# A change to a kernel

A Trainium2 kernel in raw Bass. Each change is traced through the code before it is run; then its result is given, and at the end why.

## The inputs

From the reference program:

~~~python
kernel_name = 'mk_decoder_postln_d1_seqx_r4_3ec612'
~~~

The reference program's inputs, by name, type and shape:

~~~text
x: float32 [8, 256, 256]
ctx_1024: float32 [8, 256, 256]
L0_attn_w_qkv: float32 [256, 768]
L0_attn_b_qkv: float32 [768]
L0_attn_w_proj: float32 [256, 256]
L0_attn_b_proj: float32 [256]
L0_xattn_Wq: float32 [256, 256]
L0_xattn_Wk: float32 [256, 256]
L0_xattn_Wv: float32 [256, 256]
L0_xattn_gru_wih: float32 [768, 256]
L0_xattn_gru_whh: float32 [768, 256]
L0_xattn_gru_bih: float32 [768]
L0_xattn_gru_bhh: float32 [768]
L0_xattn_slot_norm_w: float32 [256]
L0_xattn_input_norm_w: float32 [256]
L0_ffn_expert_sel: float32 [16, 256]
L0_ffn_keys: float32 [16, 256, 64]
L0_ffn_values: float32 [16, 64, 256]
L0_ffn_route_scale: float32 [1]
~~~

## The kernel

This version passes the check below. Parts that the changes do not touch are left out, as marked.

~~~python
from contextlib import ExitStack
import concourse.bass as bass
from concourse import mybir
F32, F32R, BF16 = mybir.dt.float32, mybir.dt.float32r, mybir.dt.bfloat16
ALU = mybir.AluOpType
ACT = mybir.ActivationFunctionType
AX = mybir.AxisListType
B, T, D = 8, 256, 256
P = 128
H, DH = 16, 16
NT = T // P
NC = D // P
G3 = 3 * D
NE, EH, TOPK = 16, 64, 4
NH = NE * EH // P
ITERS = 3
PAIRS = B // 2
LN_EPS, RMS_EPS = 1e-5, 1e-6
MASKED = -1e30
HI, LO = 0, 1
PASSES = ((HI, HI), (HI, LO), (LO, HI))
HI_FIRST = ((HI, HI), (LO, HI), (HI, LO))
UNITS = 2 * ITERS
QUADS = 4 * B
LEAD = 4
TAIL = 8
HIDDEN = 6
K_ROWS = 2 * 3 * DH
CROSS_LINKS = UNITS * 2 + 2 * 2
EXPERT_LINKS = 2 * 11
EXPERT_LINKS_BEFORE = 9
def due(per, i, k, back=0, step=1):
    return (i * per + (1 - back) * per + k) * step
def pair_of(quad, c):
    return 2 * (quad % 4) + c
def after(engine, signal, count):
    if count > 0:
        engine.wait_ge(signal, count)
def decoder_layer(nc, x, xT, ctx, w_qkv, w_proj, wq, wk, wv, wihT, whhT, eselT, keys, values, cols, lines, out):
    stack = ExitStack()
    with stack:
        def sb(name, shape, dt=F32, where=stack):
            return where.enter_context(nc.sbuf_tensor(name, shape, dt))
        def sem(name):
            return stack.enter_context(nc.semaphore(name))
        events = []
        passed = sem("passed")
        def event(name, per, step=1):
            events.append((sem(name), per * step))
            return events[-1][0]
# ... lines 51 to 136 left out
        q_rows = nc.dram_tensor("q_rows", (B, 8, 48, NC * T), F32, kind="Internal").ap()
        k_rows = nc.dram_tensor("k_rows", (B, 8, 48, NC * T), F32, kind="Internal").ap()
# ... lines 139 to 147 left out
        logT = sb("logT", [NE, 2, T])
        x2T_hl = sb("x2T_hl", [P, 2, 2, NC, T], F32R)
        sv = ExitStack()
        spread32 = sb("spread32", [P, NH, P], where=sv)
        sv.close()
        values_hl = sb("values_hl", [P, 2, NH, D], F32R)
        x2 = sb("x2", [P, B * NT, D])
        keys_hl = sb("keys_hl", [P, 2, NC, NE * EH], F32R)
        prb = sb("prb", [P, NT, 24])
        prbx = sb("prbx", [P, NT, 24])
        top8 = sb("top8", [P, NT, 8])
        gate = sb("gate", [P, NT, NE])
        gsum = sb("gsum", [P, NT])
        ginv = sb("ginv", [P, NT])
        gateT_hl = sb("gateT_hl", [P, 2, T], F32R)
        spread = sb("spread", [P, NH, P], F32R)
        st = ExitStack()
        st_ihT = sb("st_ihT", [P, NC, G3], where=st)
        st.close()
        s2 = ExitStack()
        hidden = sb("hidden", [P, NC, T], where=s2)
        s_max = sb("s_max", [P, 2, NT], where=s2)
        s_sum = sb("s_sum", [P, 2, NT], where=s2)
        s_inv = sb("s_inv", [P, 2, NT], where=s2)
        tot = sb("tot", [P, T], where=s2)
        inv_tot = sb("inv_tot", [P, T], where=s2)
        cand = sb("cand", [P, NC, T], where=s2)
        diff = sb("diff", [P, NC, T], where=s2)
        stats2 = sb("stats2", [P, 2 * NT, 6], where=s2)
        mv2 = sb("mv2", [P, 2 * NT, 2], where=s2)
        std2 = sb("std2", [P, 2, 2, NT], where=s2)
        s2.close()
        bank = [stack.enter_context(nc.psum_tensor(f"bank{n}", [P, 512], F32)) for n in range(8)]
        def halves(b):
            return bank[b][:, :].rearrange("p (a n) -> p a n", a=2)
        w_in = [sem(f"w_in{n}") for n in range(9)]
        consts = sem("consts")
        prep_mm = sem("prep_mm")
        prep_act = sem("prep_act")
        prep_pool = sem("prep_pool")
        prep_dve = sem("prep_dve")
        ffn_in, ffn_hi, ffn_lo = sem("ffn_in"), sem("ffn_hi"), sem("ffn_lo")
        x_arr = [sem(f"x_arr{j}") for j in range(2)]
        xT_arr, xT_hi, xT_lo = sem("xT_arr"), sem("xT_hi"), sem("xT_lo")
        xr_ok = sem("xr_ok")
        q_mm, q_hi, q_lo = sem("q_mm"), sem("q_hi"), sem("q_lo")
        k_mm, k_hi, k_lo = sem("k_mm"), sem("k_hi"), sem("k_lo")
        v_mm, v_ok = sem("v_mm"), sem("v_ok")
        xT_first = [sem(f"xT_first{b}") for b in range(2)]
        spot_in, spot_ok = sem("spot_in"), sem("spot_ok")
        set_mm, set_q, set_k = sem("set_mm"), sem("set_q"), sem("set_k")
        rows_out = [sem(f"rows_out{b}") for b in range(2)]
        ops_in = [[sem(f"ops_in{b}{h}") for h in range(2)] for b in range(2)]
        n_mm, max_ok = sem("n_mm"), sem("max_ok")
        neg_mm, neg_ok = sem("neg_mm"), sem("neg_ok")
        neg_in = [sem(f"neg_in{h}") for h in range(2)]
        t_mm, exp_ok, sel_ok, pv_mm = sem("t_mm"), sem("exp_ok"), sem("sel_ok"), sem("pv_mm")
        a_ok, yT_mm, inv_ok, yn_ok = sem("a_ok"), sem("yT_mm"), sem("inv_ok"), sem("yn_ok")
        y_mm, y_hi, y_lo = sem("y_mm"), sem("y_hi"), sem("y_lo")
        pr_mm, u1_ok = sem("pr_mm"), sem("u1_ok")
        ln1, var1, rstd1, x1_ok = sem("ln1"), sem("var1"), sem("rstd1"), sem("x1_ok")
        x1T_mm, x1T_ok = sem("x1T_mm"), sem("x1T_ok")
        c_arr = [event(f"c_arr{j}", 1, 16) for j in range(2)]
        c_sq, c_mean, c_rstd, c_kept = event("c_sq", 2), event("c_mean", 2), event("c_rstd", 2), event("c_kept", 1)
        cT_mm, cT_hi, cT_lo = event("cT_mm", 2), event("cT_hi", 2), event("cT_lo", 2)
        kT_mm, kT_hi, kT_lo = event("kT_mm", 2), event("kT_hi", 2), event("kT_lo", 2)
        vg_mm, vg_hi, vg_lo = event("vg_mm", 6), event("vg_hi", 6), event("vg_lo", 6)
        sl_ok, sl_hi, sl_lo = event("sl_ok", UNITS), event("sl_hi", UNITS), event("sl_lo", UNITS)
        sq_ok, sq_sum = event("sq_ok", UNITS), event("sq_sum", UNITS)
        ss_mm, ms_ok, rs_ok = event("ss_mm", UNITS), event("ms_ok", UNITS), event("rs_ok", UNITS)
        rb_mm, rb_ok = event("rb_mm", UNITS), event("rb_ok", UNITS)
        sc_mm, sc_ok = event("sc_mm", UNITS), event("sc_ok", UNITS)
        smax_ok, e_ok, z_ok = event("smax_ok", UNITS), event("e_ok", UNITS), event("z_ok", UNITS)
        si_ok, sh_ok = event("si_ok", UNITS), event("sh_ok", UNITS)
        tt_mm, tt_ok, it_ok = event("tt_mm", UNITS), event("tt_ok", UNITS), event("it_ok", UNITS)
        at_ok, at_hi, at_lo = event("at_ok", UNITS), event("at_hi", UNITS), event("at_lo", UNITS)
        r_mm, z_mm, hn_mm, xn_mm = (event(n, UNITS) for n in ("r_mm", "z_mm", "hn_mm", "xn_mm"))
        r_ok, zt_ok, g_ok, np_ok, n_ok, hb_ok = (event(n, UNITS) for n in ("r_ok", "zt_ok", "g_ok", "np_ok", "n_ok", "hb_ok"))
        uu_ok, uT_mm = event("uu_ok", 2), event("uT_mm", 2)
        var2, rstd2, x2_ok = event("var2", 2), event("rstd2", 2), event("x2_ok", 2)
        xf_ok = event("xf_ok", 2)
        tT_mm, tT_hi, tT_lo = event("tT_mm", 2), event("tT_hi", 2), event("tT_lo", 2)
        lg_mm, lg_ok, lT_mm, lx_ok = event("lg_mm", 2), event("lg_ok", 2), event("lT_mm", 2), event("lx_ok", 2)
        gt_ok, gT_mm, gT_hi, gT_lo = event("gt_ok", 2), event("gT_mm", 2), event("gT_hi", 2), event("gT_lo", 2)
        h_mm, h_relu, gb_mm = event("h_mm", 8), event("h_relu", 8), event("gb_mm", 8)
        h_ok, h_hi, h_lo = event("h_ok", 8), event("h_hi", 8), event("h_lo", 8)
        o_mm, u3_ok = event("o_mm", 2), event("u3_ok", 2)
        var3, rstd3, y_ok = event("var3", 2), event("rstd3", 2), event("y_ok", 2)
        stored = [event(f"stored{j}", 1, 16) for j in range(2)]
        cross_chain, expert_chain, last_chain = sem("cross_chain"), sem("expert_chain"), sem("last_chain")
        links = [0]
        def next_link():
            links[0] += 1
            return links[0]
        BESIDE = {(0, 0): [("neg", 4, 1), ("k", 2, 2)], (0, 1): [("k", 2, 3)], (1, 1): [("yT", 2, -1)],
                  (2, 0): [("neg", 4, 2), ("v", 2, 2)], (2, 1): [("y", 2, -1)],
                  (3, 0): [("x1T", 2, -2)], (3, 1): [("pr", 2, -1)],
                  (4, 0): [("neg", 4, 3), ("v", 2, 3)], (5, 1): [("yT", 2, 0)],
                  (6, 0): [("neg", 4, 4), ("q", 2, 4)], (6, 1): [("y", 2, 0)],
                  (7, 0): [("x1T", 2, -1), ("q", 2, 5)], (7, 1): [("pr", 2, 0)]}
        BOUNDS = {"neg": (0, 16), "k": (2, 8), "q": (2, 8), "v": (2, 8), "yT": (0, 8), "y": (0, 8), "pr": (0, 8), "x1T": (0, 8)}
        QUADS_AND_TAIL = range(-LEAD, QUADS + TAIL)
        FIRST_BESIDE = {(-4, 0): [("v", 0), ("v", 1)], (-1, 2): [("w", 0)], (0, 2): [("w", 1)], (1, 0): [("w", 2)],
                        (1, 2): [("w", 3)], (2, 2): [("w", 4)]}
        def beside(quad, third):
            period, place = divmod(quad, 8)
            work = list(FIRST_BESIDE.get((quad, third), ()))
            for name, per, first in BESIDE.get((place, third), ()):
                low, high = BOUNDS[name]
                if low <= per * period + first < high:
                    work.append((name, per * period + first))
            return work
        W_READ = (12, 13, 14, 15, 16)
        BESIDE_BANK, BESIDE_FREE = {}, {}
        turn, freed = 0, {6: None, 7: None}
        for quad in QUADS_AND_TAIL:
            for third in range(3):
                for name, n in beside(quad, third):
                    turn += turn % 2 == 0 and (name, n) == ("x1T", B - 1)
                    for part in range(2 if name == "yT" else 1):
                        b = 6 + turn % 2
                        BESIDE_BANK[name, n, part], BESIDE_FREE[name, n, part] = b, freed[b]
                        freed[b] = {"neg": (neg_ok, n + 1), "k": (k_lo, n + 1), "q": (q_lo, n + 1), "v": (v_ok, n + 1), "w": (prep_dve, W_READ[n] if name == "w" else 0),
                                    "yT": (yn_ok, 2 * n + part + 1), "y": (y_lo, n + 1), "pr": (u1_ok, n + 1),
                                    "x1T": (x1T_ok, n + 1)}[name]
                        turn += 1
        VALUE_BLOCKS = [(c, blocks) for c in range(NC) for blocks in (slice(0, 4 * P), slice(4 * P, G3))]
        def set_bank(s, use):
            return 2 + (3 * s + use) % 4
        def context(j):
            cT, kT, *vg = ((0, 1, 3, 2, 0), (1, 0, 3, 6, 7))[j]
            jobs = [(("cT", j), cT, cT_lo, 2, 2 + j + 1), (("kT", j), kT, kT_lo, 2, 2 + j + 1)]
            return jobs + [(("vg", 3 * j + g), vg[g], vg_lo, 6, 6 + 3 * j + g + 1) for g in range(3)]
        def front(u):
            return [(("ss", u), MEANS_BANK[u], ms_ok, UNITS, u + 1), (("sc", u), 3, sc_ok, UNITS, u + 1), (("rb", u), 1, rb_ok, UNITS, u + 1)]
        def mid(u):
            return [(("tt", u), 2, tt_ok, UNITS, u + 1), (("r", u), 4, r_ok, UNITS, u + 1), (("z", u), 5, zt_ok, UNITS, u + 1),
                    (("hn", u), 6, hb_ok, UNITS, u + 1)]
        def back(u):
            return [(("xn", u), 7, np_ok, UNITS, u + 1)]
        MEANS_BANK = [0] * (UNITS + 1) + [1]
        jobs2 = []
        for u in range(UNITS):
            jobs2 += (front(u + 1) if 0 < u < UNITS - 1 else front(u + 1)[1:]) + back(u)
            jobs2 += context(0)[:1] if u == 4 else []
            jobs2 += mid(u + 1) if u + 1 < UNITS else []
            jobs2 += front(UNITS)[:1] + context(0)[1:] + context(1)[:1] if u == 4 else []
        jobs2 += context(1)[1:2] + mid(UNITS)[:1] + context(1)[2:] + [(("uT", 0), 2, x2_ok, 2, 1)] + front(UNITS + 1)[:1]
        jobs2 += mid(UNITS)[1:] + [(("uT", 1), 0, x2_ok, 2, 2)]
        BANK2 = {job[0]: job[1] for job in jobs2}
        FIRST_BANK = {("cT", 0): (0, max_ok, 3 * QUADS), ("kT", 0): (1, max_ok, 3 * QUADS),
                      ("vg", 0): (0, cT_lo, due(2, -1, 3)), ("vg", 1): (1, kT_lo, due(2, -1, 3)),
                      ("vg", 2): (0, vg_lo, due(6, -1, 7)), ("cT", 1): (1, vg_lo, due(6, -1, 8)),
                      ("kT", 1): (0, vg_lo, due(6, -1, 9)), ("vg", 3): (1, cT_lo, due(2, -1, 4)),
                      ("vg", 4): (1, vg_lo, due(6, -1, 10)), ("vg", 5): (0, kT_lo, due(2, -1, 4)),
                      ("ss", UNITS): (2, exp_ok, 3 * QUADS), ("sc", UNITS): (3, exp_ok, 3 * QUADS),
                      ("rb", UNITS): (2, ms_ok, due(UNITS, -1, UNITS + 1)),
                      ("ss", UNITS + 1): (2, rb_ok, due(UNITS, -1, UNITS + 1)), ("tt", UNITS): (2, ms_ok, due(UNITS, -1, UNITS + 2)),
                      ("r", UNITS): (4, a_ok, 2 * B - 1), ("z", UNITS): (5, a_ok, 2 * B), ("hn", UNITS): (6, x1T_ok, B - 1)}
        def context_bank(key, first):
            return FIRST_BANK[key][0] if first else BANK2[key]
        EXPERT_ORDER = [("gb", 0), ("gb", 1), ("gT", 1), ("h", 4), ("gb", 2), ("h", 5), ("gb", 3), ("tT", 0),
                        ("h", 6), ("gb", 4), ("h", 7), ("gb", 5), ("tT", 1), ("gb", 6), ("lg", 0), ("gb", 7),
                        ("half", 0), ("lT", 0), ("o", 0), ("lg", 1), ("half", 1), ("gT", 0), ("o", 1), ("lT", 1),
                        ("h", 0), ("h", 1), ("h", 2), ("h", 3)]
        FIRST_ORDER = [("gb", 0), ("gb", 1), ("h", 4), ("h", 5), ("gb", 2), ("h", 6), ("gb", 3), ("gT", 1), ("h", 7), ("gb", 4), ("tT", 0)] + EXPERT_ORDER[11:]
        AHEAD = (("tT", 0), ("tT", 1), ("lg", 0), ("lT", 0), ("lg", 1), ("gT", 0), ("lT", 1), ("h", 0), ("h", 1), ("h", 2), ("h", 3))
        FIRST_TEXT = (1, 3)
        LAST_TEXT = (0, 2)
        jobs3 = []
        for name, n in EXPERT_ORDER:
            b, signal, per = {"tT": (n, tT_lo, 2), "lg": (n, lg_ok, 2), "lT": (n, lx_ok, 2), "gT": (n, gT_lo, 2),
                              "h": (4 + n % 2, h_relu, 8), "gb": (6 + n % 2, h_ok, 8), "half": (2 + n, u3_ok, 2), "o": (2 + n, u3_ok, 2)}[name]
            jobs3.append(((name, n), b, signal, per, n + 1 + (per if (name, n) in AHEAD else 0)))
        def bank_free(jobs, i, key, final=False):
            at = [job[0] for job in jobs].index(key)
            b = jobs[at][1]
            before = [job for job in jobs[:at] if job[1] == b and not (final and job[4] > job[3])]
            last = [job for job in jobs if job[1] == b][-1]
            _, _, signal, per, k = before[-1] if before else last
            return b, signal, due(per, i, k, back=0 if before else 1)
        def split3(pe, dst, left, right, first, last):
            for n, (a, b) in enumerate(PASSES):
                mm = pe.matmul(dst, left(a), right(b), start=first and n == 0, stop=last and n == 2,
                               skip_group_check=True)
            return mm
        def transpose4(pe, b, src):
            for c in range(2):
                for t in range(2):
                    mm = pe.transpose(halves(b)[:, c, t * P:(t + 1) * P], src(t, c), ident[:, :])
            return mm
        VG_ROWS = (((0, 2, 0),), ((0, 1, 0), (1, 1, 1)), ((0, 2, 1),))
        def f32(ap):
            return ap.bitcast(F32)
        block = stack.enter_context(nc.Block())
        @block.sync
        def _(sp):
            def rows(w, n):
                return w.rearrange("(c p) n -> p c n", p=P)
            def load_x(n):
                after(sp, u1_ok, n - 1)
                sp.dma_start(x_in[:, n % 2, :, :], x[n, :, :].rearrange("(t p) d -> p t d", p=P)).then_inc(x_arr[n % 2], 16)
            def load_xT(pair):
                after(sp, xT_lo, 2 * pair)
                sp.dma_start(xT_in[:, :, :], rows(xT[pair, :, :], NC)).then_inc(xT_arr, 16)
            def rows_of(mem, n):
                return mem[n, :, :, :].rearrange("s (a d) w -> s d a w", a=3)
            def write_q(pair, b):
                sp.wait_ge(q_lo, 2 * pair + 2)
                dst = rows_of(q_rows, 2 * pair + b)
                hi = f32(q_hl[:, HI, b, :, :]).rearrange("p c t -> p (c t)")
                for part in range(2):
                    sp.dma_start(dst[:, :, part, :], hi).then_inc(rows_out[b], 16)
                sp.dma_start(dst[:, :, 2, :], f32(q_hl[:, LO, b, :, :]).rearrange("p c t -> p (c t)")).then_inc(rows_out[b], 16)
            def write_k(pair, b):
                sp.wait_ge(k_lo, 2 * pair + 2)
                dst = rows_of(k_rows, 2 * pair + b)
                hi = f32(k_hl[:, HI, b, :, :]).rearrange("p c t -> p (c t)")
                for part in range(0, 3, 2):
                    sp.dma_start(dst[:, :, part, :], hi).then_inc(rows_out[b], 16)
                sp.dma_start(dst[:, :, 1, :], f32(k_hl[:, LO, b, :, :]).rearrange("p c t -> p (c t)")).then_inc(rows_out[b], 16)
            def operands(n, half):
                sp.wait_ge(rows_out[n % 2], 16 * 6 * ((n + 1) // 2))
                after(sp, t_mm, 3 * (4 * (n - 2) + 2 * half + 2))
                pairs = slice(4 * half, 4 * half + 4)
                for e in range(2):
                    sp.dma_start(f32(q_op[48 * e:48 * e + 48, n % 2, e, pairs, :]).rearrange("p q t -> p (q t)"),
                                 q_rows[n, :, :, :].rearrange("(s e) r w -> e r s w", e=2)[e, :, 2 * half:2 * half + 2, :]
                                 ).then_inc(ops_in[n % 2][half], 16)
                sp.dma_start(f32(k_op[0:K_ROWS, n % 2, pairs, :]).rearrange("p q t -> p (q t)"),
                             k_rows[n, :, :, :].rearrange("(s e) r w -> (e r) s w", e=2)[:, 2 * half:2 * half + 2, :]
                             ).then_inc(ops_in[n % 2][half], 16)
            def maxima(hh):
                n, half = hh // 2, hh % 2
                sp.wait_ge(neg_ok, hh + 1)
                for e in range(2):
                    sp.dma_start(f32(q_op[K_ROWS:K_ROWS + 1, n % 2, e, 4 * half:4 * half + 4, :]),
                                 f32(negT[4 * e:4 * e + 4, hh % 2, :])).then_inc(neg_in[hh % 2], 16)
            sp.dma_start(cols_sb[:, :], cols).then_inc(w_in[0], 16)
            sp.dma_start(st_qkv[:, 0, :, :], rows(w_qkv[0, :, :], NC)).then_inc(w_in[1], 16)
            sp.dma_start(xT_in[:, :, 0:T], rows(xT[0, :, :], NC)[:, :, 0:T]).then_inc(xT_first[0], 16)
            sp.dma_start(st_qkv[:, 1, :, :], rows(w_qkv[1, :, :], NC)).then_inc(w_in[2], 16)
            sp.dma_start(xT_in[:, :, T:], rows(xT[0, :, :], NC)[:, :, T:]).then_inc(xT_first[1], 16)
            sp.dma_start(st_qkv[:, 2, :, :], rows(w_qkv[2, :, :], NC)).then_inc(w_in[3], 16)
            sp.dma_start(st_wk[:, :, :], rows(wk, NC)).then_inc(w_in[5], 16)
            sp.dma_start(st_wq[:, :, :], rows(wq, NC)).then_inc(w_in[5], 16)
            sp.dma_start(lines_sb[:, :, :], lines.rearrange("p (a n) -> p a n", a=2)).then_inc(w_in[4], 16)
            sp.dma_start(st_wv[:, :, :], rows(wv, NC)).then_inc(w_in[6], 16)
            sp.dma_start(st_ihT[:, :, :], rows(wihT, NC)).then_inc(w_in[6], 16)
            sp.dma_start(st_hhT[:, :, :], rows(whhT, NC)).then_inc(w_in[7], 16)
            sp.dma_start(st_proj[:, :, :], rows(w_proj, NC)).then_inc(w_in[8], 16)
            sp.dma_start(st_esel[:, :, :], rows(eselT, NC)).then_inc(w_in[8], 16)
            load_xT(1)
            write_q(0, 1)
            write_k(0, 1)
            load_x(0)
            load_x(1)
            for quad in QUADS_AND_TAIL:
                period, place = divmod(quad, 8)
                if 0 <= quad < QUADS - 8:
                    for signal, count in events[quad::QUADS - 8]:
                        sp.sem_inc(signal, count)
                if quad == QUADS - 10:
                    for j in range(2):
                        sp.dma_start(c_in[:, j, :, :], ctx[j, :, :].rearrange("(t p) d -> p t d", p=P)).then_inc(c_arr[j], 16)
                if place == 0:
                    if 1 <= 2 * period + 1 < B:
                        operands(2 * period + 1, 1)
                    if 1 <= period + 1 < PAIRS:
                        write_q(period + 1, 0)
                    if 2 <= 2 * period < B:
                        load_x(2 * period)
                elif place == 1 and 1 <= period + 1 < PAIRS:
                    write_k(period + 1, 0)
                elif place == 2 and 2 <= 2 * period + 2 < B:
                    operands(2 * period + 2, 0)
                    write_q(period + 1, 1)
                elif place == 3 and 1 <= period + 1 < PAIRS:
                    write_k(period + 1, 1)
                elif place == 4:
                    if 2 <= 2 * period + 2 < B:
                        operands(2 * period + 2, 1)
                    if 2 <= 2 * period + 1 < B:
                        load_x(2 * period + 1)
                elif place == 6:
                    if 1 <= 2 * period + 3 < B:
                        after(sp, consts, 14 if period == -1 else 0)
                        operands(2 * period + 3, 0)
                    if 2 <= period + 3 < PAIRS:
                        load_xT(period + 3)
                if quad % 2 == 0 and 0 <= quad // 2 + 1 < 2 * B:
                    maxima(quad // 2 + 1)
            sp.wait_ge(x1T_ok, B)
            def load_context(i):
                for j in range(2):
                    sp.wait_ge(cT_mm, due(2, i, j + 1, back=1))
                    sp.sem_inc(passed, 1)
                    sp.wait_ge(c_sq, due(2, i, j + 1, back=1))
                    sp.sem_inc(passed, 1)
                    sp.dma_start(c_in[:, j, :, :], ctx[i * 2 + j, :, :].rearrange("(t p) d -> p t d", p=P)).then_inc(c_arr[j], 16)
            sp.dma_start(st_keys[:, :, :], rows(keys, NC)).then_inc(ffn_in, 16)
            sp.dma_start(st_values[:, :, :], rows(values, NH)).then_inc(ffn_in, 16)
            with sp.Fori(1, PAIRS) as i:
                load_context(i)
            with sp.Fori(0, PAIRS) as i:
                for j in range(2):
                    sp.wait_ge(y_ok, due(2, i, j + 1))
                    sp.sem_inc(passed, 1)
                    sp.dma_start(out[i * 2 + j, :, :].rearrange("(t p) d -> p t d", p=P), y_out[:, j, :, :]).then_inc(stored[j], 16)
            for j in range(2):
                sp.wait_ge(stored[j], 16 * (PAIRS + 1))
        @block.gpsimd
        def _(pool):
            pool.memset(mean_col[:, :], 1.0 / D).then_inc(consts, 1)
            pool.memset(ident[:, :], 0.0).then_inc(consts, 1)
            pool.memset(mask32[:, :], 0.0).then_inc(consts, 1)
            pool.wait_ge(consts, 3)
            pool.affine_select(out=ident[:, :], in_=ident[:, :], compare_op=ALU.not_equal, fill=1.0,
                               base=0, pattern=[[-1, P]], channel_multiplier=1).then_inc(consts, 1)
            pool.affine_select(out=mask32[:, :], in_=mask32[:, :], compare_op=ALU.is_ge, fill=MASKED,
                               base=0, pattern=[[-1, P]], channel_multiplier=1).then_inc(consts, 1)
            pool.wait_ge(consts, 5)
            pool.tensor_copy(ident16[:, :], ident[:, :]).then_inc(consts, 1)
            for e in range(4):
                pool.tensor_copy(mask16[:, e, :], mask32[:, :]).then_inc(consts, 1)
            pool.memset(half_neg[:, :], -0.5).then_inc(consts, 1)
            pool.memset(f32(spot[:, :, :]), 0.0).then_inc(consts, 1)
            pool.wait_ge(consts, 12)
            pool.wait_ge(spot_in, 1)
            def rows_of_part(kind, e, part):
                at = 3 * DH * e + DH * part
                pool.tensor_copy(spot[:, kind, at:at + DH], spot_col[:, e, :]).then_inc(spot_ok, 1)
# ... lines 480 to 496 left out
            def rstd(i, var, ev, std, k, slot):
                pool.wait_ge(var, due(2, i, k))
                pool.tensor_tensor(std[:, 1, :], std[:, 0, :], half_neg[:, :], ALU.pow).then_inc(ev, 1)
            def text_lo(piece):
                pool.wait_ge(xT_hi, piece + 1)
                pool.tensor_tensor(xT_hl[:, LO, piece % 2, :], xT_in[:, piece % 2, :], f32(xT_hl[:, HI, piece % 2, :]),
                                   ALU.subtract).then_inc(xT_lo, 1)
# ... lines 504 to 508 left out
            def causal(tile, quad, third):
                pool.wait_ge(exp_ok, 3 * quad + third + 1)
                pool.affine_select(out=tile, in_=tile, compare_op=ALU.is_ge, fill=0.0, base=0,
                                   pattern=[[0, 4], [1, P]], channel_multiplier=-1).then_inc(sel_ok, 1)
            def inverse_std(n):
                pool.wait_ge(var1, n + 1)
                pool.tensor_tensor(std1[:, n % 2, 1, :], std1[:, n % 2, 0, :], half_neg[:, :], ALU.pow).then_inc(rstd1, 1)
            def context_scale(r):
                for j in range(2):
                    pool.wait_ge(c_mean, due(2, r, 2 + j + 1))
                    pool.tensor_tensor(c_rs[:, j, :], c_ms[:, j, :], half_neg[:, :], ALU.pow).then_inc(c_rstd, 1)
            def add_squares(i, u):
                pool.wait_ge(sq_ok, due(UNITS, i, u + 1))
                pool.tensor_tensor(sq[:, 0, :], sq[:, 0, :], sq[:, 1, :], ALU.add).then_inc(sq_sum, 1)
            def next_slots_lo(i, j):
                pool.wait_ge(sl_hi, due(UNITS, i, UNITS + j + 1))
                pool.tensor_tensor(slots_hl[:, j, LO, :, :], x1T[:, :, bass.ds((i + 1) * (2 * T) + j * T, T)],
                                   f32(slots_hl[:, j, HI, :, :]), ALU.subtract).then_inc(sl_lo, 1)
            def slot_norm(i, u):
                j = u % 2
                pool.wait_ge(ms_ok, due(UNITS, i, u + 1))
                pool.tensor_tensor(s_rs[:, j, :], s_ms[:, j, :], half_neg[:, :], ALU.pow).then_inc(rs_ok, 1)
# ... lines 531 to 614 left out
            def experts(i, first=False):
                for j in range(2):
                    for g in range(4):
                        n = 4 * j + g
                        pool.wait_ge(h_hi, due(8, i, n + 1))
                        pool.tensor_tensor(hid_hl[:, j, LO, 2 * g:2 * g + 2, :], hid[:, n % HIDDEN, :, :],
                                           f32(hid_hl[:, j, HI, 2 * g:2 * g + 2, :]), ALU.subtract).then_inc(h_lo, 1)
                        if first and n == 4:
                            rstd(PAIRS - 1, var2, rstd2, std2[:, 1], 2, 1)
                for j in range(2):
                    rstd(i, var3, rstd3, std3, j + 1, j)
# ... lines 626 to 629 left out
        def _(act):
            def copy(dst, src, **kw):
                return act.activation(dst, src, ACT.Copy, **kw)
# ... lines 633 to 647 left out
            def queries_hi(n, b):
                operand_hi(n, q_mm, q_hl, bq_col[:, n % 2:n % 2 + 1], q_hi, b)
            def keys_hi(n, b):
                operand_hi(n, k_mm, k_hl, bq_col[:, NC + n % 2:NC + n % 2 + 1], k_hi, b)
            def first_text_hi(batch):
                act.wait_ge(xT_first[batch], 16)
                copy(xT_hl[:, HI, :, batch * T:(batch + 1) * T], xT_in[:, :, batch * T:(batch + 1) * T]).then_inc(xT_hi, 1)
# ... lines 655 to 659 left out
            def set_queries(s):
                for e in range(2):
                    act.wait_ge(set_mm, 3 * s + e + 1)
                    copy(q_op[0:K_ROWS, 0, e, 2 * s:2 * s + 2, :], halves(set_bank(s, e))[0:K_ROWS, :, :]).then_inc(set_q, 1)
            def maxima_out(hh):
                act.wait_ge(neg_mm, hh + 1)
                after(act, neg_in[hh % 2], 32 * (hh // 2))
                copy(negT[:, hh % 2, :], bank[BESIDE_BANK["neg", hh, 0]][0:8, 0:T]).then_inc(neg_ok, 1)
            def exps(quad, third):
# ... lines 669 to 671 left out
                act.activation(dst, bank[2 + (3 * quad + third) % 2][:, :].rearrange("p (h n) -> p h n", h=4 if third == 2 else 2),
                               ACT.Exp).then_inc(exp_ok, 1)
            def heads_out(n, half):
                act.wait_ge(pv_mm, 4 * n + 2 * half + 2)
                after(act, yT_mm, 2 * n)
                copy(a_sb[:, half, :], bank[4 + half][:, :]).then_inc(a_ok, 1)
            def heads_hi(n):
                act.wait_ge(y_mm, n + 1)
                after(act, pr_mm, n)
                copy(y_hl[:, HI, :, :], halves(BESIDE_BANK["y", n, 0])).then_inc(y_hi, 1)
            def text_out(n):
                act.wait_ge(x1T_mm, n + 1)
                copy(x1T[:, :, n * T:(n + 1) * T], halves(BESIDE_BANK["x1T", n, 0])).then_inc(x1T_ok, 1)
# ... lines 685 to 689 left out
            def context_text_hi(r, j, first=False):
                act.wait_ge(cT_mm, due(2, r, 2 + j + 1))
                act.wait_ge(vg_mm, due(6, r, 6 + 3 * j))
                copy(cT_hl[:, HI, :, :], halves(context_bank(("cT", j), first))).then_inc(cT_hi, 1)
# ... lines 694 to 707 left out
            def context_hi(r, j):
                context_keys_hi(r, j)
                for g in range(3):
                    context_values_hi(r, j, g)
# ... lines 712 to 717 left out
            def next_text(i, j):
                return x1T[:, :, bass.ds((i + 1) * (2 * T) + j * T, T)]
# ... lines 720 to 727 left out
            def scale(i, u, b=1):
                act.wait_ge(rb_mm, due(UNITS, i, u + 1))
                copy(rs_bc[:, u % 2, :], bank[b][:, 0:T]).then_inc(rb_ok, 1)
# ... lines 731 to 859 left out
            def cross(i, last=False):
# ... lines 861 to 884 left out
                for u in range(UNITS):
# ... lines 886 to 899 left out
                    if last and u < 4:
                        part, staged = ((keys_hl, st_keys), (values_hl, st_values))[u // 2]
                        half = slice(u % 2 * (NC if u < 2 else NH) // 2, (u % 2 + 1) * (NC if u < 2 else NH) // 2)
                        act.wait_ge(ffn_in, 32)
                        act.wait_ge(consts, 25)
                        copy(part[:, HI, half, :], staged[:, half, :]).then_inc(ffn_hi, 1)
                    if u < 4:
                        hidden_out(i, u + 1)
# ... lines 908 to 948 left out
            def experts(i, last, first=False):
                def hidden_hi(n):
                    j, g = n // 4, n % 4
                    act.wait_ge(h_ok, due(8, i, n + 1))
                    act.wait_ge(o_mm, due(2, i, j + 1, back=1))
                    copy(hid_hl[:, j, HI, 2 * g:2 * g + 2, :], hid[:, n % HIDDEN, :, :]).then_inc(h_hi, 1)
                hidden_hi(0)
                if not first:
                    gates_hi(i, 1, 1)
                hidden_hi(1)
                relu(i, 4)
                if not first:
                    hidden_hi(2)
                relu(i, 5)
                if first:
                    gates_hi(0, 1, FIRST_TEXT[1])
                    hidden_hi(2)
                hidden_hi(3)
                relu(i, 6)
                if not (last or first):
                    expert_text_hi(i + 1, 0, 0)
                hidden_hi(4)
                relu(i, 7)
                if first:
                    expert_text_hi(i + 1, 0, 0)
                hidden_hi(5)
                hidden_hi(6)
                hidden_hi(7)
                if not last:
                    expert_text_hi(i + 1, 1, 1)
                    exp_logits(i + 1, 0, 0)
                    gates_hi(i + 1, 0, 0)
                    exp_logits(i + 1, 1, 1)
                    for n in range(4):
                        relu(i + 1, n)
# ... lines 984 to 996 left out
            def sub_hi(dst, src, hi):
                return dve.tensor_tensor(dst, src, f32(hi), ALU.subtract)
# ... lines 999 to 1003 left out
            def text_lo(piece):
                dve.wait_ge(xT_hi, piece + 1)
                sub_hi(xT_hl[:, LO, piece % 2, :], xT_in[:, piece % 2, :], xT_hl[:, HI, piece % 2, :]).then_inc(xT_lo, 1)
# ... lines 1007 to 1016 left out
            def set_keys(s):
                dve.wait_ge(set_mm, 3 * s + 3)
                dve.tensor_copy(k_op[0:K_ROWS, 0, 2 * s:2 * s + 2, :], halves(set_bank(s, 2))[0:K_ROWS, :, :]).then_inc(set_k, 1)
# ... lines 1020 to 1023 left out
            def queries_lo(n, b):
                operand_lo(n, q_hl, bq_col[:, n % 2:n % 2 + 1], q_hi, q_lo, b)
            def keys_lo(n, b):
                operand_lo(n, k_hl, bq_col[:, NC + n % 2:NC + n % 2 + 1], k_hi, k_lo, b)
# ... lines 1028 to 1059 left out
            def heads_lo(n):
                dve.wait_ge(y_hi, n + 1)
                sub_hi(y_hl[:, LO, :, :], halves(BESIDE_BANK["y", n, 0]), y_hl[:, HI, :, :]).then_inc(y_lo, 1)
# ... lines 1063 to 1088 left out
            def context_text_lo(r, j, first=False):
                dve.wait_ge(cT_hi, due(2, r, 2 + j + 1))
                sub_hi(cT_hl[:, LO, :, :], halves(context_bank(("cT", j), first)), cT_hl[:, HI, :, :]).then_inc(cT_lo, 1)
# ... lines 1092 to 1148 left out
            def keep_scale(i):
                dve.wait_ge(c_rstd, due(2, i, 2 + 2))
                dve.tensor_copy(c_now[:, :, :], c_rs[:, :, :]).then_inc(c_kept, 1)
# ... lines 1152 to 1284 left out
            def layer_norm(i, chain, per, src, stats, mv, std, var, rstd, k, result, ok):
                moments(i, chain, per, src, stats, mv, std, var)
                normal(i, src, mv, std, rstd, k, result, ok)
# ... lines 1288 to 1292 left out
            def expert_text_lo(i, j, b):
                dve.wait_ge(tT_hi, due(2, i, j + 1))
                sub_hi(x2T_hl[:, j, LO, :, :], halves(b), x2T_hl[:, j, HI, :, :]).then_inc(tT_lo, 1)
            def logits(i, j, b):
                dve.wait_ge(lg_mm, due(2, i, j + 1))
                dve.tensor_copy(logT[:, j, :], bank[b][0:NE, 0:T]).then_inc(lg_ok, 1)
            def route(i, r, j):
                def linked():
                    dve.wait_ge(expert_chain, i * EXPERT_LINKS + next_link())
# ... lines 1302 to 1330 left out
            def gates_lo(i, j, b):
                dve.wait_ge(gT_hi, due(2, i, j + 1))
                sub_hi(gateT_hl[32:32 + NE, j, :], bank[b][0:NE, 0:T], gateT_hl[0:NE, j, :]).then_inc(gT_lo, 1)
# ... lines 1334 to 1384 left out
                def norm(j):
                    normal(i, lambda t: halves(BANK2["uT", j])[:, t, :], mv2[:, j * NT:(j + 1) * NT], std2[:, j], rstd2, j + 1,
                           lambda t: x2[:, bass.ds(i * (2 * NT) + j * NT + t, 1), :], x2_ok)
# ... lines 1388 to 1443 left out
            def last_norm(j):
                normal(PAIRS - 1, lambda t: halves(LAST_TEXT[j])[:, t, :], mv2[:, j * NT:(j + 1) * NT], std2[:, j], rstd2, j + 1,
                       lambda t: x2[:, 2 * NT * (PAIRS - 1) + j * NT + t, :], x2_ok)
            def text(i, j):
                dve.wait_ge(tT_mm, due(2, i, j + 1, back=1))
                dve.sem_inc(passed, 1)
                dve.tensor_copy(x2f[:, j, :, :], x2[:, bass.ds(i * (2 * NT) + j * NT, NT), :]).then_inc(xf_ok, 1)
            def experts(i, last, first=False):
                links[0] = EXPERT_LINKS_BEFORE * (1 if first else 2)
                def gated(n):
                    dve.wait_ge(h_relu, due(8, i, n + 1))
                    dve.wait_ge(gb_mm, due(8, i, n + 1))
                    dve.tensor_tensor(hid[:, n % HIDDEN, :, :], halves(6 + n % 2), hid[:, n % HIDDEN, :, :], ALU.mult).then_inc(h_ok, 1)
                gated(0)
                if not first:
                    gates_lo(i, 1, 1)
                gated(1)
                if first:
                    route(0, 0, 1)
                elif not last:
                    text(i + 1, 0)
                gated(2)
                if first:
                    last_norm(0)
                    gates_lo(0, 1, FIRST_TEXT[1])
                elif not last:
                    text(i + 1, 1)
                gated(3)
                if first:
                    text(1, 0)
                    text(1, 1)
                gated(4)
                if first:
                    last_moments(1)
                elif not last:
                    expert_text_lo(i + 1, 0, 0)
                gated(5)
                if first:
                    expert_text_lo(i + 1, 0, 0)
                gated(6)
                if first:
                    last_norm(1)
                gated(7)
                if not last:
                    logits(i + 1, 0, 0)
                    expert_text_lo(i + 1, 1, 1)
                    route(i, i + 1, 0)
                    logits(i + 1, 1, 1)
                for j in range(2):
                    if j and not last:
                        gates_lo(i + 1, 0, 0)
                    dve.wait_ge(o_mm, due(2, i, j + 1))
                    dve.wait_ge(y_ok, due(2, i, 1 if j else 2, back=1 - j))
                    dve.tensor_tensor(u3[:, :, :], halves(2 + j), x2[:, bass.ds(i * (2 * NT) + j * NT, NT), :], ALU.add).then_inc(u3_ok, 1)
                    dve.wait_ge(u3_ok, due(2, i, j + 1))
                    dve.wait_ge(stored[j], due(1, i, 1, back=1, step=16))
                    moments(i, expert_chain, EXPERT_LINKS, lambda t: u3[:, t, :], stats3, mv3, std3, var3)
                    if j and not last:
                        route(i, i + 1, 1)
                    normal(i, lambda t: u3[:, t, :], mv3, std3, rstd3, j + 1, lambda t: y_out[:, j, t, :], y_ok)
                assert last or links[0] == 2 * EXPERT_LINKS_BEFORE + EXPERT_LINKS
# ... lines 1505 to 1509 left out
        def _(pe):
# ... lines 1511 to 1634 left out
            def context_values_of(r, j, g, first=False):
                b = free_bank(r, ("vg", 3 * j + g), first)
                for half in range(2):
                    t, blk = divmod(2 * g + half, 3)
                    for c in range(NC):
                        mm = split3(pe, halves(b)[:, half, :], lambda a: cT_hl[:, a, c, t * P:(t + 1) * P],
                                    lambda a: v_w_hl[:, a, c, blk * D:(blk + 1) * D], c == 0, c == 1)
                mm.then_inc(vg_mm, 1)
            def context_values(r, j):
                for g in range(3):
                    context_values_of(r, j, g)
# ... lines 1646 to 1723 left out
                                    lambda a: xT_hl[:, a, c, batch * T:(batch + 1) * T], c == 0, c == 1)
                mm.then_inc((q_mm, k_mm)[which], 1)
            def set_rows(s):
                if s == 0:
                    pe.wait_ge(spot_ok, 12)
                    pe.wait_ge(q_lo, 1)
                    pe.wait_ge(k_lo, 1)
                for use in range(3):
                    fill = 3 * s + use
                    b = set_bank(s, use)
                    if fill == 3:
                        pe.wait_ge(q_lo, 2)
                    elif fill > 3 and (fill - 4) % 3 == 2:
                        pe.wait_ge(set_k, (fill - 4) // 3 + 1)
                    elif fill > 3:
                        pe.wait_ge(set_q, 2 * ((fill - 4) // 3) + (fill - 4) % 3 + 1)
                    rows = slice(32 * s, 32 * s + 32)
                    hl, high, low = (q_hl, use, 2 + use) if use < 2 else (k_hl, 4, 5)
                    pe.matmul(bank[b][0:K_ROWS, :], spot[rows, high, :], hl[rows, HI, 0, :, :], start=True, stop=False)
                    pe.matmul(bank[b][0:K_ROWS, :], spot[rows, low, :], hl[rows, LO, 0, :, :], start=False, stop=True
                              ).then_inc(set_mm, 1)
            def context_weights(n, b):
                if n == 0:
                    pe.wait_ge(w_in[5], 32)
                    for c in range(NC):
                        for o in range(NC):
                            mm = pe.matmul(halves(b)[:, c, :], st_wk[:, o, c * P:(c + 1) * P], st_wq[:, o, :], start=o == 0, stop=o == 1)
                else:
                    pe.wait_ge(w_in[6], 32)
                    c, blocks = VALUE_BLOCKS[n - 1]
                    for o in range(NC):
                        mm = pe.matmul(bank[b][:, 0:blocks.stop - blocks.start], st_wv[:, o, c * P:(c + 1) * P], st_ihT[:, o, blocks],
                                       start=o == 0, stop=o == 1)
                mm.then_inc(prep_mm, 1)
            pe.wait_ge(prep_dve, 2)
            pe.wait_ge(xT_lo, 1)
            project_first(4, 0, 0)
            pe.wait_ge(prep_dve, 3)
            project_first(6, 0, 1)
            pe.wait_ge(xT_lo, 2)
            project_first(5, 1, 0)
            set_rows(0)
            project_first(7, 1, 1)
            for s in range(1, 4):
                set_rows(s)
            pe.wait_ge(prep_dve, 4)
            pe.wait_ge(k_lo, 2)
            pe.wait_ge(consts, 19)
            for quad in QUADS_AND_TAIL:
                for third in range(3):
                    if quad + LEAD < QUADS:
                        natural(quad + LEAD, third)
                    if 0 <= quad < QUADS:
                        turned(quad, third)
                    if third == 2 and 0 <= quad - 1 < QUADS:
                        heads(quad - 1)
                    for name, n in beside(quad, third):
                        work_beside(name, n)
                first_context(quad)
            def text_logits(i, j, b):
                pe.wait_ge(tT_lo, due(2, i, j + 1))
                for c in range(NC):
                    mm = split3(pe, bank[b][0:NE, 0:T], lambda a: eselT_hl[:, a, c, :], lambda a: x2T_hl[:, j, a, c, :], c == 0, c == 1)
                mm.then_inc(lg_mm, 1)
            def turned_logits(i, j, b):
                pe.wait_ge(lg_ok, due(2, i, j + 1))
                pe.sem_inc(passed, 1)
                for t in range(NT):
                    mm = pe.transpose(bank[b][:, t * NE:(t + 1) * NE], logT[:, j, t * P:(t + 1) * P], ident[0:NE, 0:NE])
                mm.then_inc(lT_mm, 1)
            def turned_gates(i, j, b):
                pe.wait_ge(gt_ok, due(2, i, j + 1))
                for t in range(NT):
                    mm = pe.transpose(bank[b][0:NE, t * P:(t + 1) * P], gate[:, t, :], ident[:, :])
                mm.then_inc(gT_mm, 1)
            def keys_of(n, b):
                j, g = n // 4, n % 4
                for half in range(2):
                    m = 2 * g + half
                    for c in range(NC):
                        mm = split3(pe, halves(b)[:, half, :], lambda a: keys_hl[:, a, c, m * P:(m + 1) * P],
                                    lambda a: x2T_hl[:, j, a, c, :], c == 0, c == 1)
                mm.then_inc(h_mm, 1)
            def cross(i, last=False):
                def inputs(u):
                    j = u % 2
                    pe.wait_ge(at_hi, due(UNITS, i, u + 1))
                    pe.wait_ge(vg_lo, due(6, i, 3 * j + 3))
                    for n, b, ev in ((0, 4, r_mm), (2, 7, xn_mm), (1, 5, z_mm)):
                        if n == 2:
                            b, read, count = bank_free(jobs2, i, ("xn", u))
                            pe.wait_ge(read, count)
                        for a, (v_part, at_part) in enumerate(HI_FIRST):
                            if n == 0 and at_part == LO:
                                pe.wait_ge(at_lo, due(UNITS, i, u + 1))
                            for m in range(NC):
                                for t in range(NT):
                                    r, q = divmod(n * D + m * P, D)
                                    mm = pe.matmul(halves(b)[:, m, :], vg_hl[:, j, v_part, 3 * t + r, q:q + P], attn_hl[:, j, at_part, t, :],
                                                   start=n == 2 and a + m + t == 0, stop=True, skip_group_check=True)
                        mm.then_inc(ev, 1)
                def text(j):
                    if last:
                        b, read, count = LAST_TEXT[j], (ms_ok, tt_ok)[j], due(UNITS, i, UNITS)
                    else:
                        b, read, count = bank_free(jobs2, i, ("uT", j))
                    pe.wait_ge(read, count)
                    pe.wait_ge(uu_ok, due(2, i, j + 1))
                    transpose4(pe, b, lambda c, t: slots[:, j, c, t * P:(t + 1) * P]).then_inc(uT_mm, 1)
                for u in range(UNITS):
                    if 0 < u < UNITS - 1:
                        mean_squares(i, u + 1)
                    if u + 1 < UNITS or not last:
                        scores(i, u + 1)
                        scales(i, u + 1)
                    inputs(u)
                    if u == 4 and not last:
                        context_text(i, 0)
                    if u + 1 < UNITS:
                        state(i, u + 1, ("r",))
                        totals(i, u + 1)
                        state(i, u + 1, ("z", "hn"))
                    if u == 4 and last:
                        pe.wait_ge(consts, 25)
                        pe.wait_ge(rb_ok, due(UNITS, i, UNITS))
                        pe.wait_ge(sc_ok, due(UNITS, i, UNITS))
                        for j in range(2):
                            transpose4(pe, FIRST_TEXT[j], lambda t, c: x2[:, j * NT + t, c * P:(c + 1) * P]).then_inc(tT_mm, 1)
                        text(0)
                    if u == 4 and not last:
                        mean_squares(i, UNITS)
                        context_keys(i, 0)
                        context_values(i, 0)
                        context_text(i, 1)
                if not last:
                    context_keys(i, 1)
                    totals(i, UNITS)
                    context_values(i, 1)
                    text(0)
                    mean_squares(i, UNITS + 1)
                    state(i, UNITS)
                if last:
                    pe.wait_ge(ffn_lo, 8)
                    text_logits(0, 0, FIRST_TEXT[0])
                    text_logits(0, 1, FIRST_TEXT[1])
                    pe.wait_ge(r_ok, due(UNITS, i, UNITS))
                    keys_of(0, 4)
                    turned_logits(0, 0, FIRST_TEXT[0])
                    turned_logits(0, 1, FIRST_TEXT[1])
                    pe.wait_ge(zt_ok, due(UNITS, i, UNITS))
                    keys_of(1, 5)
                    for n in (2, 3):
                        pe.wait_ge(h_relu, due(8, 0, n - 1))
                        keys_of(n, 4 + n % 2)
                    pe.wait_ge(lx_ok, due(2, 0, 1))
                    turned_gates(0, 0, FIRST_TEXT[0])
                    text(1)
                else:
                    text(1)
            with pe.Fori(0, PAIRS - 1) as i:
                cross(i)
            cross(PAIRS - 1, last=True)
            def text(j):
                transpose4(pe, j, lambda t, c: x2f[:, j, t, c * P:(c + 1) * P]).then_inc(tT_mm, 1)
            def experts(i, last, first=False):
                for name, n in FIRST_ORDER if first else EXPERT_ORDER:
                    ahead = (name, n) in AHEAD
                    if ahead and last:
                        continue
                    if first and (name, n) == ("gT", 1):
                        pe.wait_ge(lx_ok, due(2, 0, 2))
                        turned_gates(0, 1, FIRST_TEXT[1])
                        continue
                    if first and (name, n) in (("tT", 0), ("half", 0)):
                        pe.wait_ge(x2_ok, due(2, PAIRS - 1, 1 if name == "tT" else 2))
                    b, read, count = bank_free(jobs3, i, (name, n), last)
                    if name != "o":
                        pe.wait_ge(read, count)
                    j = n // 4 if name in ("h", "gb") else n
                    g = n % 4
                    r = i + 1 if ahead else i
                    if name == "tT":
                        pe.wait_ge(xf_ok, due(2, i, j + 1))
                        text(j)
                    elif name == "lg":
                        text_logits(r, j, b)
                    elif name == "lT":
                        turned_logits(r, j, b)
                    elif name == "gT":
                        turned_gates(r, j, b)
                    elif name == "h":
                        keys_of(n, b)
                    elif name == "gb":
                        pe.wait_ge(gT_lo, due(2, i, j + 1))
                        for half in range(2):
                            mm = pe.matmul(halves(b)[:, half, :], spread[:, 2 * g + half, :], gateT_hl[:, j, :], start=True, stop=True)
                        mm.then_inc(gb_mm, 1)
                    else:
                        t = 1 if name == "o" else 0
                        pe.wait_ge(h_lo, due(8, i, 4 * j + 4))
                        for m in range(NH):
                            mm = split3(pe, halves(b)[:, t, :], lambda a: hid_hl[:, j, a, m, t * P:(t + 1) * P],
                                        lambda a: values_hl[:, a, m, :], m == 0, m == NH - 1)
                        if name == "o":
                            mm.then_inc(o_mm, 1)
            experts(0, False, True)
            with pe.Fori(1, PAIRS - 1) as i:
                experts(i, False)
            experts(PAIRS - 1, True)
def laid_out(inputs):
    import numpy as _np
    def of(name):
        return _np.asarray(inputs[name])
    def by_column(name):
        return of(name).reshape(-1, P).T
    order = _np.arange(D).reshape(2, 4, 2, DH).transpose(1, 0, 2, 3).reshape(D)
    w_qkv = of('L0_attn_w_qkv').reshape(D, 3, D).transpose(1, 0, 2)
    cols = [by_column('L0_attn_b_qkv')[:, 0:2 * NC], by_column('L0_xattn_gru_bih'), by_column('L0_xattn_gru_bhh'),
            by_column('L0_xattn_slot_norm_w'), by_column('L0_xattn_input_norm_w'),
            _np.broadcast_to(of('L0_ffn_route_scale'), (P, 1))]
    lines = [_np.broadcast_to(of('L0_attn_b_qkv')[2 * D:][order], (P, D)), _np.broadcast_to(of('L0_attn_b_proj'), (P, D))]
    return {
        'x': of('x'), 'xT': of('x').reshape(PAIRS, 2 * T, D).transpose(0, 2, 1), 'ctx': of('ctx_1024'), 'w_qkv': _np.stack([w_qkv[0], w_qkv[1], w_qkv[2][:, order]]),
        'w_proj': of('L0_attn_w_proj')[order],
        'wq': of('L0_xattn_Wq'), 'wk': of('L0_xattn_Wk'), 'wv': of('L0_xattn_Wv'),
        'wihT': of('L0_xattn_gru_wih').T, 'whhT': of('L0_xattn_gru_whh').T, 'eselT': of('L0_ffn_expert_sel').T,
        'keys': of('L0_ffn_keys').transpose(1, 0, 2).reshape(D, NE * EH), 'values': of('L0_ffn_values').reshape(NE * EH, D),
        'cols': _np.concatenate(cols, axis=1), 'lines': _np.concatenate(lines, axis=1),
    }
def kernel(**inputs):
    import numpy as _np
    import concourse.bacc as _bacc
    from concourse import mybir as _mybir
    from concourse.bass_utils import run_bass_kernel_spmd as _run
    nc = _bacc.Bacc("TRN2", target_bir_lowering=False, num_devices=1)
    arrays, args = {}, {}
    for name, a in laid_out(inputs).items():
        a = _np.ascontiguousarray(a)
        arrays[f"in_{name}_dram"] = a
        args[name] = nc.dram_tensor(f"in_{name}_dram", a.shape, _mybir.dt.from_np(a.dtype), kind="ExternalInput").ap()
    args["out"] = nc.dram_tensor("out_dram", (B, T, D), _mybir.dt.float32, kind="ExternalOutput").ap()
    decoder_layer(nc, **args)
    r = _run(nc, [arrays], core_ids=[0])
    return r.results[0]["out_dram"]
~~~

## The check

Each version is built for the chip and then run in the instruction-level simulator with its race detector on. The run must end, and the outputs must be finite and agree with the reference within bounds. A version can fail by a data race, a semaphore race, a deadlock, NaN or inf, wrong values, a read of memory that it has not written, or a refusal by the build. The simulator fills memory that was never written with NaN and refuses most reads of bytes that still belong to an earlier tile.

## Change 1, to the kernel above

~~~diff
--- before.py
+++ after.py
@@ -310,7 +310,10 @@
                         ("h", 6), ("gb", 4), ("h", 7), ("gb", 5), ("tT", 1), ("gb", 6), ("lg", 0), ("gb", 7),
                         ("half", 0), ("lT", 0), ("o", 0), ("lg", 1), ("half", 1), ("gT", 0), ("o", 1), ("lT", 1),
                         ("h", 0), ("h", 1), ("h", 2), ("h", 3)]
-        FIRST_ORDER = [("gb", 0), ("gb", 1), ("h", 4), ("h", 5), ("gb", 2), ("h", 6), ("gb", 3), ("gT", 1), ("h", 7), ("gb", 4), ("tT", 0)] + EXPERT_ORDER[11:]
+        FIRST_ORDER = [("gb", 0), ("gb", 1), ("h", 4), ("h", 5), ("gb", 2), ("h", 6), ("gb", 3), ("gT", 1), ("h", 7), ("gb", 4),
+                       ("tT", 0), ("gb", 5), ("tT", 1), ("gb", 6), ("gb", 7), ("lg", 0)] + EXPERT_ORDER[16:]
+        LAST_ORDER = [("gb", 0), ("gb", 1), ("gT", 1), ("h", 4), ("gb", 2), ("h", 5), ("gb", 3), ("h", 6), ("gb", 4), ("h", 7), ("gb", 5),
+                      ("half", 0), ("gb", 6), ("gb", 7), ("o", 0), ("half", 1), ("o", 1)]
         AHEAD = (("tT", 0), ("tT", 1), ("lg", 0), ("lT", 0), ("lg", 1), ("gT", 0), ("lT", 1), ("h", 0), ("h", 1), ("h", 2), ("h", 3))
         FIRST_TEXT = (1, 3)
         LAST_TEXT = (0, 2)
@@ -1886,10 +1889,8 @@
             def text(j):
                 transpose4(pe, j, lambda t, c: x2f[:, j, t, c * P:(c + 1) * P]).then_inc(tT_mm, 1)
             def experts(i, last, first=False):
-                for name, n in FIRST_ORDER if first else EXPERT_ORDER:
+                for name, n in FIRST_ORDER if first else LAST_ORDER if last else EXPERT_ORDER:
                     ahead = (name, n) in AHEAD
-                    if ahead and last:
-                        continue
                     if first and (name, n) == ("gT", 1):
                         pe.wait_ge(lx_ok, due(2, 0, 2))
                         turned_gates(0, 1, FIRST_TEXT[1])
~~~

### Trace

1. The diff, hunk by hunk.
- Hunk 1a: FIRST_ORDER swaps ("lg",0) and ("gb",7). The old tail EXPERT_ORDER[11:16] was gb5, tT1, gb6, lg0, gb7; the new one is gb5, tT1, gb6, gb7, lg0. It touches banks 0 and 7, and lg_mm, gb_mm, tT_lo, h_ok.
- Hunk 1b: new LAST_ORDER. The old filtered order ended gb5, gb6, gb7, half0, o0, half1, o1; now half0 precedes gb6 and gb7. It touches banks 2, 6, 7, and h_lo, u3_ok, h_ok, gb_mm.
- Hunk 2: the last round uses LAST_ORDER and the `ahead and last` skip goes.

2. Are the job sets intact? EXPERT_ORDER[16] is ("half",0), so FIRST_ORDER has 16 + 12 = 28 jobs, as before (11 + 17). LAST_ORDER holds 8 gb, gT1, h4..h7, 2 half and 2 o, which is 17 = 28 − 11 AHEAD jobs. None is in AHEAD, so the removed `continue` is dead. Each semaphore is incremented in the same order by name, and the counts hold.

3. `bank_free` indexes jobs3, which is built from EXPERT_ORDER, so the wait values do not change. The order per bank is also unchanged. First round: bank 0 has tT0, lg0, lT0, gT0; bank 7 has gb1, gb3, gb5, gb7. Last round: bank 2 has half0, o0; bank 6 has gb0, gb2, gb4, gb6.

4. First round, can gb7 before lg0 deadlock? With i=0, gb7 waits on `h_ok` due(8,0,6)=14, from gated(5), and on `gT_lo` due(2,0,2)=4. gated(5) needs gb5 and h_relu for h5, both issued earlier on PE. Before it DVE runs last_moments(1) and gates_lo(0,1), which old gb6 and gb7 depended on as well. lg0 waits on tT_lo due(2,1,1)=5, from `expert_text_lo(i + 1, 0, 0)` just after gated(5). That needs ACT `expert_text_hi(1,0,0)` after relu(7), which follows tT0. `logits(1,0,0)` sits after gated(7) on DVE, so feeding gb7 first matches DVE's order and no cycle forms.

5. What ordering did lg0 give gb7? The tT_lo≥5 wait covers DVE's read of bank 0. gb7 writes bank 7 and reads spread and gateT_hl[:,1], each guarded by its own waits from step 4. lg0 moves later and gains order. It writes bank 0 behind tT_lo≥5, its own wait.

6. Last round (i=3), can half0 ahead of gb6 deadlock? half0 waits on u3_ok: no earlier bank-2 job exists in jobs3, so last is ("o",0), k=1, back=1, giving due(2,3,1,back=1)=7. DVE produces that in round 2 at j=0. It also waits on `h_lo` due(8,3,4)=36. Pool's n=3 needs h_hi 36, from ACT hidden_hi(3). ACT's order is hi0, gates_hi, hi1, relu4, hi2, relu5, hi3. hidden_hi(3) needs h_ok 36 (gated(3), after gb3) and o_mm due(2,3,1,back=1)=7 from round 2. Every producer precedes gb5 on PE, so half0 can proceed without gb6.

7. Does half0 delay gb6 or gb7 for ever? gb6 waits on h_ok due(8,3,5)=37, from gated(4); gb7 waits on 38. Both depend on h4, h5, gb4, gb5 only. half1 waits on h_lo 40, which needs gated(7) and hence gb7, still issued ahead of it. The chain ends.

8. Does the earlier half0 race on bank 2? It writes `halves(2)[:,0,:]`. The previous reader is round 2's `tensor_tensor(u3, halves(2 + j), ...)`, closed by u3_ok≥7. During rounds 1 to 3 bank 2 serves only half0 and o0; LAST_TEXT uses it in cross and round 0. The next reader waits on o_mm 9, carried by o0's last matmul. The Trainium skill's TensorE page states that matmuls complete in program order, so o_mm also covers half0.

9. Does half0 read hid_hl[:,0] safely? LO is covered by h_lo≥36, and HI by the chain h_hi→pool→h_lo. The old placement added waits on h_ok 37 and 38, which concern banks 6 and 7 only. No later writer of hid_hl[:,0] exists in the final round.

10. Accumulation flags: gb6 and gb7 with `start=True` now fall between half0 and o0. The Trainium skill's PSUM page says a start clears written-bits only in its own bank, here 6 and 7. half0's group of 24 matmuls is contiguous and finished before o0 starts on bank 2, and o0's start clears bits, not half0's data.

11. The hid slots: gb6 and gb7 carry gb_mm 39 and 40, and gated(6) and gated(7) on slots 0 and 1 only start later. The bodies of relu, gates_hi, expert_text_hi and last_moments are left out and are not guessed at; on the printed lines the PE waits they follow (h6 and h7 after gb2 and gb3) are unmoved. gb_mm 15/16 no longer implies tT_lo≥5, but DVE itself produced that signal.

12. Weighing: no fault found. The riskiest new access is half0's earlier write to bank 2 with its read of hid_hl[:,0], closed by `pe.wait_ge(read, count)` at u3_ok≥7 and `pe.wait_ge(h_lo, due(8, i, 4 * j + 4))` at 36. The version is expected to pass.

Verdict before the run: it passes the check (chance of passing: 91 in 100).

### Result

The version passed the check.

## Why change 1 passed

A near version failed with a data race:

~~~text
PsumBankConflict: PSUM bank conflict (core 0): DVE READ(bank7) and the earlier PE WRITE(bank7) both use PSUM bank 7, partitions 0-31, and nothing orders them: the earlier instruction is PE instruction #3984 and engine DVE is only synchronized with PE instructions through #3976.
Prior Instruction I-7380 :  PE Matmult out=[dt.float32@bank7_set+256:[[512, 128], [1, 256]]] in=[dt.float32r@gateT_hl_set+256:[[512, 128], [1, 256]], dt.float32r@spread_set+896:[[1024, 128], [1, 128]]] start_tensor_calc=True stop_tensor_calc=True tile_size=(128, 128) tile_position=(0, 0)  update:S[gb_mm]++1
[cut]
~~~

From that version to this one:

~~~diff
--- before.py
+++ after.py
@@ -312,5 +312,5 @@
                         ("h", 0), ("h", 1), ("h", 2), ("h", 3)]
         FIRST_ORDER = [("gb", 0), ("gb", 1), ("h", 4), ("h", 5), ("gb", 2), ("h", 6), ("gb", 3), ("gT", 1), ("h", 7), ("gb", 4),
-                       ("tT", 0), ("gb", 5), ("tT", 1), ("gb", 6), ("gb", 7), ("lg", 0)] + EXPERT_ORDER[15:]
+                       ("tT", 0), ("gb", 5), ("tT", 1), ("gb", 6), ("gb", 7), ("lg", 0)] + EXPERT_ORDER[16:]
         LAST_ORDER = [("gb", 0), ("gb", 1), ("gT", 1), ("h", 4), ("gb", 2), ("h", 5), ("gb", 3), ("h", 6), ("gb", 4), ("h", 7), ("gb", 5),
                       ("half", 0), ("gb", 6), ("gb", 7), ("o", 0), ("half", 1), ("o", 1)]
~~~

The change reorders TensorE jobs while every wait value that `bank_free` gives still comes from `jobs3`, built from EXPERT_ORDER. By the code, an order is safe only if it holds each job of its round once and keeps each semaphore's increments in sequence.

The weakest place is the splice in FIRST_ORDER. Its 16 written entries must replace EXPERT_ORDER's first 16; index 15 is ("gb", 7), index 16 is ("half", 0). `EXPERT_ORDER[16:]` adds 12 jobs, 28 in all, with eight gb.

The near version's `EXPERT_ORDER[15:]` issues ("gb", 7) again after ("lg", 0). Its wait on `h_ok` is 14, long met, so it overwrites bank 7. The message's prior instruction I-7380 fits: `spread_set+896` is block 7, `gateT_hl_set+256` is j = 1, and it increments gb_mm. The DVE reader is cut from the message; it is likely `gated(7)`, reading `halves(6 + n % 2)` after `gb_mm` reaches 16, a count the first ("gb", 7) already supplies. In the passing version that single job is the last write of the round to bank 7, so the wait covers it.

The Trainium skill's page "PSUM — Partial Sum Buffer" states that two engines on one bank and quadrant at once raise a collision error and corrupt reads. The chip: not run.

The trace in hindsight. The forecast was right. Step 2 decided it: index 16 is ("half",0), 16 + 12 = 28 jobs, so no job is doubled; the near version broke exactly there. Step 7 is false in "Both depend on h4, h5, gb4, gb5 only": gated(4) and gated(5) also follow gated(0) to gated(3) and `gates_lo(i, 1, 1)` on DVE, and their `h_relu` counts come from ACT behind hidden_hi(0) to hidden_hi(2); all need only PE jobs ahead of half0, so the finding stands. Step 4 is false in saying that old gb6 depended on `last_moments(1)`: gb6 waits on `h_ok` 13, from gated(4), which DVE runs before `last_moments(1)`; only gb7 depended on it. Step 11 is false for gb_mm 15: gb6 already preceded ("lg", 0) in the old order, so only gb_mm 16 implied tT_lo≥5. Neither error changes the verdict. The waits 14, 4, 5, 7, 36, 37, 38, 40 and 9 recount correctly. Steps 4, 6 and 11 rested on left-out bodies (relu, gates_hi, expert_text_hi, last_moments); the pass settles them in the simulator only.

To carry over. When a job order is partly rewritten by hand and spliced onto a slice of another list, index the slice and count every job once: waits computed from the original list do not cover a doubled PSUM write.
